# A change to a kernel

A Trainium2 kernel in raw Bass. Each change is traced through the code before it is run; then its result is given, and at the end why.

## The inputs

From the reference program:

~~~python
kernel_name = 'mk_hybrid_d1_jaxref_r8_379b2b'
~~~

The reference program's inputs, by name, type and shape:

~~~text
L0_attn_a_x: float32 [4, 512, 128]
L0_attn_a_Wq: float32 [128, 128]
L0_attn_a_Wk: float32 [128, 128]
L0_attn_a_Wv: float32 [128, 128]
L0_attn_a_Wo: float32 [128, 128]
L0_attn_a_bo: float32 [128]
L0_attn_b_A: float32 [256, 16]
L0_attn_b_Bm: float32 [256, 16]
L0_attn_b_Cm: float32 [16, 256]
L0_attn_b_Dv: float32 [256]
L0_attn_b_W_dt: float32 [256, 1]
L0_attn_b_conv_w: float32 [256, 1, 3]
L0_attn_b_W_in: float32 [512, 128]
L0_attn_b_W_out: float32 [128, 256]
L0_ffn_Wg: float32 [8, 128]
L0_ffn_bg: float32 [8]
L0_ffn_bias: float32 [8]
L0_ffn_W1: float32 [8, 512, 128]
L0_ffn_b1: float32 [8, 512]
L0_ffn_W2: float32 [8, 128, 512]
L0_ffn_b2: float32 [8, 128]
L0_ffn_Ws1: float32 [512, 128]
L0_ffn_bs1: float32 [512]
L0_ffn_Ws2: float32 [128, 512]
L0_ffn_bs2: float32 [128]
~~~

## The kernel

This version passes the check below. Parts that the changes do not touch are left out, as marked.

~~~python
from contextlib import ExitStack
import numpy as np
import concourse.bass as bass
from concourse import mybir
ALU = mybir.AluOpType
ACT = mybir.ActivationFunctionType
AX = mybir.AxisListType
F32 = mybir.dt.float32
F16 = mybir.dt.float16
I32 = mybir.dt.int32
BF16 = mybir.dt.bfloat16
P = 128
D = 128
B = 4
L = 512
TT = L // P
# ... lines 17 to 23 stand in the diff
C = F // P
N = 16
# ... lines 26 to 31 left out
HP = H // 2
PAIRS = B * HP
QUADS = PAIRS // 2
MAX_UNITS = ((0, 1), (2,), (3,))
# ... lines 36 to 43 stand in the diff
HALVES = ((0, 3), (1, 2))
Q = 4
PIECES = 8
PIECE = X * F // PIECES
PRODUCTS = [(0, 0), (1, 0), (0, 1)]
ORDER = [E] + list(range(E))
GATE_PAD = 16
# ... lines 51 to 63 stand in the diff
TOP = 2.0 ** 14
EXPONENT = 0x7F800000
TINY = 2.0 ** -60
RING = 3
# ... lines 68 to 100 left out
GROUPS = (0, 4, 13, 26, NT)
EXPERTS = (0, 13, 26, NT)
IN_RANGE = "a tile's expert is a count of at most E, its rows lie below E + 1 lists"
BIAS_ROWS = 3 * E * C
# ... lines 105 to 114 left out
NEAR = 2
# ... lines 116 to 125 left out
NORMS = 8
# ... lines 127 to 185 left out
def count_of(unit):
    return HOMES[unit][1]
# ... lines 188 to 194 stand in the diff
        def sem(name):
            return ctx.enter_context(nc.semaphore(name))
        ps = ctx.enter_context(nc.psum_tensor("ps", [P, 8, 512], F32))
# ... lines 198 to 213 left out
        neg_eye = sb("neg_eye", [P, 2, P], BF16)
        mask_qk = sb("mask_qk", [P, 2, P], BF16)
        mask_kq = sb("mask_kq", [P, 2, P], BF16)
        ones = sb("ones", [2, P])
        minus_half = sb("minus_half", [P, TT])
# ... lines 219 to 221 left out
        x_all = sb("x_all", [P, B, TT, D])
# ... lines 223 to 239 left out
        rope_c = sb("rope_c", [P, TT, 2 * D])
        rope_s = sb("rope_s", [P, TT, 2 * D])
        q_words = sb("q_words", [P, 4096])
        k_words = sb("k_words", [P, 2048])
        parts = q_words[:, 0:1536].bitcast(BF16).rearrange("p (n k l) -> p n k l", n=PARTS, k=2)
        qk_rows = q_words[:, 1536:3584].rearrange("p (k s l) -> p k s l", k=2, s=2)
        cos, sin = (k_words[:, L * i:L * (i + 1)] for i in range(2))
        max_words = sb("max_words", [P, 2, 2, TT])
        max_rows = sb("max_rows", [4 * TT, 2, P], BF16)
        v_flat = sb("v_tok", [P, 2 * TT * HP * VS + VW])
        v_tok = v_flat[:, 0:2 * TT * HP * VS].rearrange("p (a t g w) -> p a t g w", a=2, t=TT, g=HP)
        fold = sb("fold", [P, Q * VW])
        heads_arena = sb("heads_arena", [P, 8192])
        kT, q1T = (heads_arena[:, 4096 * i:4096 * (i + 1)].bitcast(BF16).rearrange("p (b a l) -> p b a l", b=2, a=HP)
                   for i in range(2))
        probs = sb("probs", [P, 2, 2, PROBS])
        weighed = sb("weighed", [P, L])
        rec = sb("rec", [P, TT, Q])
        att = sb("att", [P, TT, D])
        attT = sb("attT", [P, L])
# ... lines 260 to 281 left out
        tops = sb("tops", [P, 4])
        bounds = sb("bounds", [P, 4])
# ... lines 284 to 291 left out
        def part(t, at, shape, dt=F32):
# ... lines 293 to 298 left out
        which = part(weighed, 7 * NT, [NT, C], BF16)
# ... lines 300 to 329 left out
        decay, step = (q_words[0:N, 3072 + L * i:3072 + L * (i + 1)] for i in range(2))
# ... lines 331 to 348 left out
        slot_free = [sem(f"slot_free{s}") for s in range(RING)]
        x_loaded = [sem(f"x_loaded{b}") for b in range(B)]
        consts_in = sem("consts_in")
        ident_in = sem("ident_in")
        ffn_in = sem("ffn_in")
        scan_in = sem("scan_in")
        pads_set = sem("pads_set")
# ... lines 356 to 360 left out
        tops_found = sem("tops_found")
        bounds_ready = sem("bounds_ready")
# ... lines 363 to 365 left out
        var_ready = sem("var_ready")
        rstd_ready = sem("rstd_ready")
        xna_ready = sem("xna_ready")
        ident16_ready = sem("ident16_ready")
# ... lines 370 to 376 stand in the diff
        max_copied = sem("max_copied")
        max_placed = [sem(f"max_placed{i}") for i in range(2)]
# ... lines 379 to 387 left out
        zeroed = sem("zeroed")
# ... lines 389 to 423 left out
        far_combined = sem("far_combined")
        xnT_ready = sem("xnT_ready")
# ... lines 426 to 434 stand in the diff
        scan_loads = [(a_mat, a_in), (bm, bm_in), (cm, cm_in), (wdt, wdt_in), (conv, conv_in),
                      ]
        fills = []
        for r in range(FFNS):
            fills += [(r, i, i * B * L + j * FILL_ROWS * P, FILL_ROWS * P) for i in range(E) for j in range(B * L // (FILL_ROWS * P))]
            fills += [(r, i, E * B * L + (i - E) * P, P) for i in range(E, FILLS)]
# ... lines 441 to 463 left out
        def slot_of(unit):
            return TURN[unit] % RING
        def bank(unit, k=0):
            return 2 * slot_of(unit) + k
        def filled(unit):
            return TURN[unit] // RING + 1
        def half_bank(n):
            return ps[:, Q2_BANK, (n % 2) * (L // 2):(n % 2 + 1) * (L // 2)].bitcast(BF16)
        @block.sync
        def _(sp):
# ... lines 474 to 529 stand in the diff
            sp.dma_start(b1e, b1e_in).then_inc(late_in, 16)
            sp.dma_start(dv_rows, dv_in).then_inc(late_in, 16)
            def tiles(r):
# ... lines 533 to 536 left out
                def weights_from(s):
                    end = min([g for g in GROUPS if g > s])
                    weights_at.extend(numbers(weight_row[0:1, s:end], E * P))
                def rows_from(s):
                    end = min([g for g in GROUPS if g > s])
# ... lines 542 to 562 left out
                for b in range(B):
                    sp.wait_ge(scattered[b], 16 * 2 * TT * (r + 1))
# ... lines 565 to 575 left out
                for q in range(YT):
                    sp.wait_ge(y_stored[q], 16 * len(range(q, (r + 1) * NT, YT)))
                for m in range(NEAR * TT):
# ... lines 579 to 584 stand in the diff
                sp.dma_start(out_dram[m // TT][:, m % TT], x_all[:, m // TT, m % TT]).then_inc(out_stored, 16)
            sp.wait_ge(out_stored, 16 * B * TT)
        @block.gpsimd
        def _(pool):
            def inverse_root(n):
                pool.wait_ge(var_ready, n + 1)
# ... lines 591 to 597 stand in the diff
            nc.gpsimd.memset(ones[:], 1.0)
            nc.gpsimd.memset(route[:], 1.0)
            nc.gpsimd.memset(score[:], -1.0)
# ... lines 601 to 607 stand in the diff
                                        ALU.add).then_inc(bias_added, 1)
            steps = [0]
            def link(ins):
# ... lines 611 to 649 stand in the diff
                norms[0] += 1
            def root_and_shift(n):
                inverse_root(n)
# ... lines 653 to 657 left out
            def combine(b):
                for t in range(TT):
                    pool.wait_ge(gathered[b * TT + t], 16)
                at = 2 * (b - NEAR)
# ... lines 662 to 667 left out
            def bias_table():
                pool.wait_ge(scales_ready, 1)
                pool.wait_ge(late_in, 80)
                rows = slice(0, BIAS_ROWS)
                scaled, rest = (bias_tmp[rows, i * P:(i + 1) * P] for i in range(2))
                high, low = bias_parts[rows, 0, :], bias_parts[rows, 1, :]
# ... lines 674 to 683 left out
            def split_rows(r, b):
# ... lines 685 to 690 left out
                high, low = (xrow_of(r, b)[:, :, k * D:(k + 1) * D] for k in range(2))
                link(nc.gpsimd.tensor_copy(high, xf_of(r, b)))
                nc.gpsimd.tensor_tensor(low, xf_of(r, b), high, ALU.subtract).then_inc(rows_ready, 1)
            def scatter(r, b):
# ... lines 695 to 700 left out
                for t in range(TT):
                    for k in range(2):
# ... lines 703 to 705 left out
                        nc.gpsimd.indirect_dma_start(rows_dram[r].ap(), bass.IndirectOffsetOnAxis(ap=idx[:, r, b, t, k:k + 1], axis=0),
                                                     xrow_words_of(r, b)[:, t, :].bitcast(I32), None).then_inc(scattered[b], 16)
            def tiles(r):
                def store(s):
# ... lines 710 to 713 left out
                    nc.gpsimd.indirect_dma_start(y_dram.ap(), bass.IndirectOffsetOnAxis(ap=goes_to[:, n % AT_GO:n % AT_GO + 1], axis=0),
# ... lines 715 to 718 left out
                next_root()
# ... lines 720 to 726 stand in the diff
            for b in range(1, B):
# ... lines 728 to 738 left out
            root_and_shift(last_norm)
# ... lines 740 to 745 stand in the diff
            root_and_shift(last_norm + 2)
# ... lines 747 to 753 left out
        def _(act):
# ... lines 755 to 767 stand in the diff
                    act.wait_ge(pv_made, n - 1)
                size = sum(L - P * j for j in PROB_UNITS[u])
                nc.scalar.activation(probs[:, n % 2, :, PROB_AT[u]:PROB_AT[u] + size], ps[:, of:of + 2, 0:size],
                                     ACT.Exp).then_inc(slot_free[slot_of(("T", n, u))], 1)
            def take_weighed(g):
                act.wait_ge(pv_made, 2 * g + 2)
                nc.scalar.copy(weighed[:], ps[:, PV_BANK, :]).then_inc(weighed_ready, 1)
            def pre_tokens(a):
                of = take(("xn", a))
                nc.scalar.copy(xnT[:], ps[:, of, :]).then_inc(slot_free[slot_of(("xn", a))], 1)
# ... lines 778 to 790 stand in the diff
                of = take(("v", a))
                for q in range(2):
                    ins = nc.scalar.copy(v_tok[:, a % 2, :, :, 2 * VW * q:2 * VW * q + HD].rearrange("p t (g h) d -> p (t g) h d", h=2),
                                         ps[:, of, :].rearrange("p (g q h d) -> p q g h d", q=2, h=2, d=HD)[:, q])
                ins.then_inc(slot_free[slot_of(("v", a))], 1)
            def post_tokens(a):
                of = take(("at", a))
                nc.scalar.copy(attT[:], ps[:, of, :]).then_inc(slot_free[slot_of(("at", a))], 1)
            def take_high_weights(k, piece):
                raw, parts, scale = ((w1_raw, w1, up_scale), (w2_raw, w2, down_scale))[k]
                if k == 0 and piece == 0:
# ... lines 802 to 815 stand in the diff
                if n >= 2 and n % 2 == 0:
# ... lines 817 to 821 left out
                if n in XN_IN:
                    pre_tokens(XN_IN[n])
                if n in Q_IN:
                    pre_queries(Q_IN[n])
                if n in K_IN:
# ... lines 827 to 834 stand in the diff
            def scan_constants():
                of = take2(("wa",))
                nc.scalar.copy(wa[:], ps[0:N, of, 0:1]).then_inc(bank_free[of], 1)
                of = take2(("sw",))
                nc.scalar.copy(step_w[:], ps[:, of, 0:STEP_AT + N]).then_inc(bank_free[of], 1)
            def tokens_T(b):
# ... lines 841 to 843 left out
                nc.scalar.copy(xnT2[:, b % 2, :], ps[:, of, :]).then_inc(bank_free[of], 1)
            def tokens_T_high(b):
                of = take2(("gx", 1, b))
                act.wait_ge(x16_ready, B + b - 1)
                nc.scalar.copy(xnT2[:, b % 2, :], ps[:, of, :]).then_inc(xnT_ready, 1)
# ... lines 849 to 852 left out
            def apply(n, src, to, ready):
                act.wait_ge(shift_ready, n - 2 * B + 1)
                for t in range(TT):
                    nc.scalar.activation(to[:, t, :], src[:, t, :], ACT.Identity, bias=shift[:, n % NORMS, t:t + 1],
                                         scale=rstd[:, n % NORMS, t:t + 1]).then_inc(ready, 1)
# ... lines 858 to 1030 left out
        def _(pe):
# ... lines 1032 to 1037 left out
            def pre_tokens(a):
                to = give(("xn", a))
                for t in range(TT):
                    pe.wait_ge(xna_ready, a * TT + t + 1)
                    mm = pe.transpose(ps[:, to, t * P:(t + 1) * P], xn[:, t, :], ident[:])
                mm.then_inc(slot_full[slot_of(("xn", a))], 1)
            def pre_rows(a, name):
                to = give((name, a))
                read_by(("xn", a))
                at = 2 * D * ("q", "k").index(name)
                for i in range(2):
                    mm = pe.matmul(ps[:, to + i, :], wqkv[:, at + i * D:at + (i + 1) * D], xnT[:], start=True, stop=True)
                mm.then_inc(slot_full[slot_of((name, a))], 1)
            def pre_values(a):
# ... lines 1052 to 1055 left out
                mm.then_inc(slot_full[slot_of(("v", a))], 1)
            def scores(n, u):
# ... lines 1058 to 1064 stand in the diff
                    for h in range(2):
                        rows = slice(W2 * h, W2 * h + MAX_AT)
                        pe.matmul(ps[:, to + h, o:o + keys], q1T[rows, a % 2, p, t * P:(t + 1) * P],
                                  kT[rows, a % 2, p, 0:keys], start=True, stop=False)
                    for r in range(2):
                        for h in range(2):
                            rows = slice(W2 * h, W2 * h + W2)
# ... lines 1072 to 1074 left out
                mm.then_inc(slot_full[slot_of(("S", n, u))], 1)
# ... lines 1076 to 1080 left out
                             ident16[:]).then_inc(max_turned, 1)
            def scores_T(n, u):
# ... lines 1083 to 1089 stand in the diff
                    for h in range(2):
                        rows = slice(W2 * h, W2 * h + MAX_AT + 2)
                        pe.matmul(ps[:, to + h, o:o + size], kT[rows, a % 2, p, j * P:(j + 1) * P],
                                  q1T[rows, a % 2, p, j * P:L], start=True, stop=False)
                    for r in range(2):
                        for h in range(2):
                            rows = slice(W2 * h, W2 * h + W2)
# ... lines 1097 to 1099 left out
                mm.then_inc(slot_full[slot_of(("T", n, u))], 1)
            def weigh_values(n):
# ... lines 1102 to 1109 left out
                at = {j: PROB_AT[u] + sum(L - P * i for i in PROB_UNITS[u] if i < j) for u in range(3) for j in PROB_UNITS[u]}
# ... lines 1111 to 1132 left out
            def project(a):
# ... lines 1134 to 1137 left out
                mm.then_inc(slot_full[slot_of(("wo", a))], 1)
            def warm_up(products):
                zeros = weighed[:].bitcast(BF16)
                for _ in range(products):
                    pe.matmul(ps[:, Q2_BANK, :], zeros[:, 0:P], zeros[:, 0:L], start=True, stop=True, skip_group_check=True)
            pe.wait_ge(warm_ready, 1)
            warm_up(4)
            pe.wait_ge(x_loaded[0], 16)
            warm_up(3)
            pe.wait_ge(ident_in, 16)
# ... lines 1148 to 1165 stand in the diff
                for u in range(3):
                    scores(n, u)
            turn_max(0)
            for n in range(PAIRS):
                a, p = divmod(n, HP)
                ahead = n + 2 < PAIRS
# ... lines 1172 to 1210 left out
            def full(unit, mm):
                mm.then_inc(bank_full[bank_of(unit)], 1)
# ... lines 1213 to 1507 left out
        def _(dve):
# ... lines 1509 to 1515 left out
            pre_link = Links(pre_step)
            core_link = Links(core_step)
            post_link = Links(post_step)
            def take(unit):
                dve.wait_ge(slot_full[slot_of(unit)], filled(unit))
                return bank(unit)
            measured = [0]
            def norm_stats(src, link, scale=1.0, of_tiles=False, minus=False):
                at = measured[0] % NORMS
                measured[0] += 1
                if not of_tiles:
                    for t in range(TT):
                        ins = nc.vector.bn_stats(stats[:, t, :], src[:, t, :])
                    link(ins)
                mean_e, sq_e, mean_o, sq_o = (stats[:, :, i] for i in (1, 2, 4, 5))
                nc.vector.tensor_tensor(mean_sum[:], mean_e, mean_o, ALU.add)
                nc.vector.tensor_tensor(mean_dif[:], mean_e, mean_o, ALU.subtract)
                link(nc.vector.scalar_tensor_tensor(sq_sum[:], sq_e, D * EPS, sq_o, ALU.add, ALU.add))
                nc.vector.tensor_scalar(mean[:, at], mean_sum[:], -0.5 if minus else 0.5, None, ALU.mult)
                link(nc.vector.scalar_tensor_tensor(mean_dif[:], mean_dif[:], 0.25 / scale ** 2, mean_dif[:], ALU.mult, ALU.mult))
                nc.vector.scalar_tensor_tensor(var_eps[:, at], sq_sum[:], 1.0 / (D * scale ** 2), mean_dif[:], ALU.mult,
                                               ALU.add).then_inc(var_ready, 1)
            def norm_apply(n, src, to, ready):
                dve.wait_ge(rstd_ready, n + 1)
# ... lines 1540 to 1560 stand in the diff
                for t in MAX_UNITS[u]:
                    keys = P * (t + 1)
# ... lines 1563 to 1565 left out
                ins.then_inc(slot_free[slot_of(("S", n, u))], 1)
            def split_max(n):
                for u in range(3):
                    dve.wait_ge(slot_free[slot_of(("S", n, u))], filled(("S", n, u)))
                halves = max_words[:, n % 2].bitcast(BF16).rearrange("p h (t w) -> p h t w", w=2)
                nc.vector.tensor_tensor(halves[:, :, :, 0], max_words[:, n % 2], halves[:, :, :, 1], ALU.subtract).then_inc(split_done, 1)
# ... lines 1572 to 1578 stand in the diff
                of = take(("w", g))
                if q == 0 and a >= 1:
                    dve.wait_ge(slot_full[slot_of(("at", a - 1))], filled(("at", a - 1)))
                sums = ps[:, of, 0:TT * Q * VW].rearrange("p (t h w) -> p t h w", t=TT, h=Q)
                core_link(nc.vector.reciprocal(rec[:], sums[:, :, :, HD]))
                nc.vector.tensor_tensor(att[:, :, Q * q * HD:Q * (q + 1) * HD].rearrange("p t (h d) -> p t h d", h=Q),
                                        sums[:, :, :, 0:HD], rec[:].unsqueeze(3).broadcast_to([P, TT, Q, HD]),
                                        ALU.mult).then_inc(slot_free[slot_of(("w", g))], 1)
            def attention_post(a):
                of = take(("wo", a))
                dve.wait_ge(bias_added, a + 1)
                nc.vector.tensor_tensor(x_all[:, a].rearrange("p t d -> p (t d)"), ps[:, of, :],
                                        x_all[:, a].rearrange("p t d -> p (t d)"),
                                        ALU.add).then_inc(slot_free[slot_of(("wo", a))], 1)
# ... lines 1593 to 1608 left out
            def take_low_weights(k, piece):
                raw, parts, scale = ((w1_raw, w1, up_scale), (w2_raw, w2, down_scale))[k]
                raw, high, low = (piece_of(t, piece) for t in (raw, parts[:, 0], parts[:, 1]))
                dve.wait_ge(high_ready, k * PIECES + piece + 1)
                nc.vector.scalar_tensor_tensor(low, raw, scale[:], high, ALU.mult,
                                               ALU.subtract).then_inc(low_ready, 1)
# ... lines 1615 to 1639 left out
            def next_apply(src, to, ready):
                norm_apply(norms[0], src, to, ready)
                norms[0] += 1
            def tokens(b):
# ... lines 1644 to 1657 stand in the diff
                row_max(0, u)
            split_max(0)
# ... lines 1660 to 1664 left out
            for n in range(PAIRS):
# ... lines 1666 to 1677 left out
                if n in XN_IN:
# ... lines 1679 to 1698 stand in the diff
            for b in range(B - 1):
                tokens(b)
            def tokens_split(b):
                dve.wait_ge(bank_free[bank_of(("gx", 0, b))], count_of(("gx", 0, b)))
                high, low = (x16T4[:, b, v, :] for v in range(2))
                post_link(nc.vector.tensor_copy(high, xnT2[:, b % 2, :]))
                nc.vector.tensor_tensor(low, xnT2[:, b % 2, :], high, ALU.subtract).then_inc(x16_ready, 1)
            def tokens_low(b):
                dve.wait_ge(bank_free[bank_of(("gx", 1, b))], count_of(("gx", 1, b)))
                nc.vector.tensor_tensor(x16T[:, b % 2, 1, :], xnT2[:, b % 2, :], x16T[:, b % 2, 0, :], ALU.subtract).then_inc(x16_ready, 1)
# ... lines 1709 to 1728 left out
            def last_rows_low():
                dve.wait_ge(last_high_ready, 1)
                high, low = (xrow_of(1, B - 1)[:, :, v * D:(v + 1) * D] for v in range(2))
                nc.vector.tensor_tensor(low, xf_of(1, B - 1), high, ALU.subtract).then_inc(last_rows_ready, 1)
            def place(r, b):
                g = r * B + b
                if b == 0:
                    post_link(nc.vector.tensor_copy(filled_rows[:], grids[:, BASE_AT:BASE_AT + E]))
                of = take2(("gr", r, b))
                earlier = ps[:, of, 0:(TT + 1) * E].rearrange("p (t e) -> p t e", e=E)
                post_link(nc.vector.tensor_tensor(rows_of[:], earlier[:, 0:TT], filled_rows[:].unsqueeze(1).broadcast_to([P, TT, E]),
                                                  ALU.add))
                nc.vector.tensor_tensor(filled_rows[:], earlier[:, TT], filled_rows[:], ALU.add).then_inc(bank_free[of], 1)
                post_link(nc.vector.tensor_tensor(rows_of[:], rows_of[:], sel[:], ALU.mult))
                nc.vector.tensor_reduce(two_rows[:, :, 1], rows_of[:], AX.X, ALU.max)
                post_link(nc.vector.tensor_reduce(row_sum[:], rows_of[:], AX.X, ALU.add))
                post_link(nc.vector.tensor_tensor(two_rows[:, :, 0], row_sum[:], two_rows[:, :, 1], ALU.subtract))
                if r == 1 and b >= 2:
                    dve.wait_ge(scattered[b - 2], 16 * 2 * TT * 2)
                nc.vector.tensor_copy(xrow_words_of(r, b)[:, :, D], two_rows[:, :, 1])
                nc.vector.tensor_copy(xrow_words_of(r, b)[:, :, D + 1], grids[:, TOK_AT + b * TT:TOK_AT + (b + 1) * TT])
                nc.vector.tensor_copy(idx[:, r, b], two_rows[:]).then_inc(idx_ready, 1)
                post_link(nc.vector.tensor_tensor(of_row[:], rows_of[:].unsqueeze(2).broadcast_to([P, TT, 2, E]),
                                                  two_rows[:].unsqueeze(3).broadcast_to([P, TT, 2, E]), ALU.is_equal))
                post_link(nc.vector.tensor_tensor(of_row[:], of_row[:], route[:, :, 0:E].unsqueeze(2).broadcast_to([P, TT, 2, E]),
                                                  ALU.mult))
                post_link(nc.vector.tensor_reduce(wts_raw[:], of_row[:], AX.X, ALU.add))
                post_link(nc.vector.tensor_scalar(wts[:, r, b], wts_raw[:], down_back[:], None, ALU.mult))
# ... lines 1757 to 1856 left out
            def scan_conv(b):
                for c in range(2):
                    dve.wait_ge(centre_ready, b * 2 + c + 1)
                    ins = nc.vector.scalar_tensor_tensor(xcv[:, b % 2, c, 1:L], ps[:, bank_of(("xc", b, c)), 0:L - 1], conv[:, c, 0:1],
                                                         xcv[:, b % 2, c, 1:L], ALU.mult, ALU.add)
                post_link(ins)
                for c in range(2):
                    of = bank_of(("xc", b, c))
                    ins = nc.vector.scalar_tensor_tensor(xcv[:, b % 2, c, 0:L - 1], ps[:, of, 1:L], conv[:, c, 2:3],
# ... lines 1866 to 1968 left out
def shape_constants():
    inv_freq = (1.0 / np.float32(10000.0) ** (np.arange(0, HD, 2, dtype=np.float32) / np.float32(HD))).astype(np.float32)
    ang = np.arange(L, dtype=np.float32)[:, None] * inv_freq[None, :]
    cos = np.repeat(np.cos(ang), 2, axis=-1)
    sin = np.repeat(np.sin(ang), 2, axis=-1) * np.where(np.arange(HD) % 2 == 0, -1.0, 1.0)
    def table(a):
        return np.tile(np.repeat(a.T, HP, 0), (2, 1)).astype(np.float32)
    def halves(a):
        return np.tile(a.reshape(2, W2, P).transpose(1, 0, 2), (2, 1, 1)).astype(mybir.dt.np(BF16))
    later = np.arange(P)[None, :] > np.arange(P)[:, None]
    rows = np.arange(P)
# ... lines 1980 to 1989 left out
    for i in range(FILLS):
        grids[:, FILL_AT + D + 2 * i] = ROWS
        grids[:, FILL_AT + D + 2 * i + 1] = 2 + P * i + rows
    return {
        "grids": grids, "counts": np.stack([later, np.ones((P, P))], 1).astype(mybir.dt.np(BF16)),
        "cos": table(cos), "sin": table(sin),
        "fold": np.tile(np.eye(Q * VW, dtype=np.float32).reshape(2, 2, VW, Q * VW).transpose(1, 0, 2, 3).reshape(Q * VW, Q * VW), (2, 1)),
# ... lines 1997 to 2003 stand in the diff
    swapped = rows[:, np.arange(HD) ^ 1]
    return rows.ravel(), swapped.ravel()
def kernel(**inputs):
# ... lines 2007 to 2013 left out
    arrays = {
# ... lines 2015 to 2034 left out
        "b1e": np.tile(a["L0_ffn_b1"].reshape(E * C, P), (3, 1)),
# ... lines 2036 to 2047 left out
~~~

## The check

Each version is built for the chip and then run in the instruction-level simulator with its race detector on. The run must end, and the outputs must be finite and agree with the reference within bounds. A version can fail by a data race, a semaphore race, a deadlock, NaN or inf, wrong values, a read of memory that it has not written, or a refusal by the build. The simulator fills memory that was never written with NaN and refuses most reads of bytes that still belong to an earlier tile.

## Change 1, to the kernel above

~~~diff
--- before.py
+++ after.py
@@ -17,7 +17,7 @@
 H = 16
 HD = D // H
 W2 = 64
-MAX_AT = 6 * HD
+MAX_AT = W2 - 2
 E = 8
 X = E + 1
 F = 512
@@ -36,8 +36,8 @@
 PROB_UNITS = ((0,), (1,), (2, 3))
 PROB_AT = (0, L, 2 * L - P)
 PROBS = sum(L - P * j for j in range(TT))
-STATS_IN = {0: 3, 1: 11}
-TOPS_TO = [0, 2, 5, 8, 11, 14, 15] + [16] * (PAIRS - 6)
+STATS_IN = {0: 2, 7: 3}
+TOPS_TO = [0, 0, 0, 2, 5, 8, 11, 14, 15] + [16] * (PAIRS - 8)
 OW = 32
 VW = 16
 VS = 2 * VW + HD + 1
@@ -51,13 +51,14 @@
 Q_SLOTS = ((0, 2, 4), (1, 3), (5,))
 K_SLOTS = ((0, 3, 5), (1, 2), (4,))
 PARTS = len(Q_SLOTS)
-PLACINGS = 4 * 6
-XN_IN = {0: 1, 6: 2, 14: 3}
-Q_IN = {1: 1, 7: 2, 15: 3}
-K_IN = {1: 1, 8: 2, 16: 3}
-V_IN = {2: 1, 9: 2, 17: 3}
-SLOTS_IN = {4: (1, 0), 5: (1, 1), 6: (1, 2), 12: (2, 0), 13: (2, 1), 14: (2, 2), 20: (3, 0), 21: (3, 1), 22: (3, 2)}
+PLACINGS = [(part, k, slot) for part in range(PARTS) for k in range(2) for slot in (Q_SLOTS, K_SLOTS)[k][part]]
+XN_IN = {0: 1, 2: 2, 10: 3}
+Q_IN = {0: 1, 3: 2, 11: 3}
+K_IN = {1: 1, 4: 2, 12: 3}
+V_IN = {1: 1, 9: 2, 17: 3}
+SLOTS_IN = {4: (1, 0, 6), 5: (1, 6, 12), **{8 * b - 6 + i: (b, 3 * i, 3 * i + 3) for b in (2, 3) for i in range(4)}}
 FILL_ROWS = 4
+EARLY_FILLS = 2 * PAIRS - len(SLOTS_IN)
 FFN_LINKS = 7
 SCAN_LINKS = 9
 X_SCALE = 2.0 ** 12
@@ -188,7 +189,7 @@
 def hybrid_block_kernel(nc, x_in, wqkv_in, wo_in, bo_in, w1_in, b1_in, w2_in, b2_in, wg_in, gate_rows_in,
                         a_in, bm_in, cm_in, dv_in, wdt_in, conv_in, win_in, win_rows_in, wout_in, b1e_in, grids_in,
                         counts_in,
-                        cos_in, sin_in, fold_in, ident_dram, neg_eye_in, mask_qk_in, mask_kq_in, minus_in, out):
+                        cos_in, sin_in, fold_in, ident_dram, neg_eye_in, mask_qk_in, mask_kq_in, out):
     with ExitStack() as ctx:
         def sb(name, shape, dt=F32):
             return ctx.enter_context(nc.sbuf_tensor(name, shape, dt))
@@ -370,7 +371,11 @@
         warm_ready = sem("warm_ready")
         wqkv_in_place = sem("wqkv_in_place")
         q_parts = sem("q_parts")
-        k_parts = sem("k_parts")
+        first_k_parts = sem("first_k_parts")
+        first_step = sem("first_step")
+        parts_ready = sem("parts_ready")
+        heads_set = sem("heads_set")
+        tables_in = sem("tables_in")
         placed = sem("placed")
         split_done = sem("split_done")
         max_turned = sem("max_turned")
@@ -426,9 +431,7 @@
         out_stored = sem("out_stored")
         x_dram = x_in.rearrange("b (t p) d -> b p t d", p=P)
         out_dram = out.rearrange("b (t p) d -> b p t d", p=P)
-        minus_rows = minus_in.unsqueeze(1).broadcast_to([2, 2 * HP, L])
-        attn_loads = [(cos, cos_in), (sin, sin_in), (kT[MAX_AT:MAX_AT + 2].rearrange("p b a l -> p (b a) l"), minus_rows),
-                      (kT[W2 + MAX_AT:W2 + MAX_AT + 2].rearrange("p b a l -> p (b a) l"), minus_rows), (fold, fold_in), (neg_eye, neg_eye_in), (mask_qk, mask_qk_in),
+        attn_loads = [(fold, fold_in), (neg_eye, neg_eye_in), (mask_qk, mask_qk_in),
                       (mask_kq, mask_kq_in), (wo, wo_in), (bo, bo_in)]
         ffn_loads = [(wg, wg_in), (gate_rows, gate_rows_in), (w1_raw, w1_in),
                      (b1, b1_in), (w2_raw, w2_in), (b2, b2_in), (grids, grids_in), (counts, counts_in)]
@@ -474,56 +477,56 @@
             sp.dma_start(x_all[:, 0], x_dram[0]).then_inc(x_loaded[0], 16)
             sp.dma_start(ident[:], ident_dram).then_inc(ident_in, 16)
             sp.dma_start(wqkv[:], wqkv_in).then_inc(wqkv_in_place, 16)
+            sp.dma_start(cos, cos_in).then_inc(tables_in, 16)
+            sp.dma_start(sin, sin_in).then_inc(tables_in, 16)
+            sp.dma_start(x_all[:, 1], x_dram[1]).then_inc(x_loaded[1], 16)
             for dst, src in attn_loads:
                 sp.dma_start(whole(dst), src).then_inc(consts_in, 16)
-            sp.dma_start(x_all[:, 1], x_dram[1]).then_inc(x_loaded[1], 16)
-            def place(b, k, part, slot):
-                to = (q1T, kT)[k]
-                for h in range(2):
-                    at = W2 * h + HD * slot
-                    sp.dma_start(to[at:at + HD, b % 2], parts[W2 * h:W2 * h + W2, part, k, :]).then_inc(placed, 16)
-            for part in range(PARTS):
+            def place(b, part, k, slot):
+                sp.dma_start((q1T, kT)[k][slot::HD, b % 2], parts[:, part, k, :]).then_inc(placed, 16)
+            sp.wait_ge(heads_set, 2)
+            for k in range(2):
+                sp.wait_ge((q_parts, first_k_parts)[k], 1)
+                for slot in (Q_SLOTS, K_SLOTS)[k][0]:
+                    place(0, 0, k, slot)
+            for part in range(1, PARTS):
                 sp.wait_ge(q_parts, part + 1)
                 for slot in Q_SLOTS[part]:
-                    place(0, 0, part, slot)
+                    place(0, part, 0, slot)
             for b in (2, 3):
                 sp.dma_start(x_all[:, b], x_dram[b]).then_inc(x_loaded[b], 16)
             for dst, src in scan_loads:
                 sp.dma_start(whole(dst), src).then_inc(scan_in, 16)
-            sp.wait_ge(ffn_in, 16 * len(ffn_loads))
             def place_max(n):
                 a, p = divmod(n, HP)
                 sp.wait_ge(max_copied, n + 1)
-                for h in range(2):
-                    for w in range(2):
-                        at, of = W2 * h + MAX_AT + w, 2 * TT * h + w
-                        sp.dma_start(q1T[at:at + 1, a % 2, p, :].rearrange("w (t k) -> w t k", t=TT),
-                                     max_rows[of:of + 2 * TT - 1:2, n % 2, :].unsqueeze(1)).then_inc(max_placed[n % 2], 16)
+                for w in range(2):
+                    sp.dma_start(q1T[MAX_AT + w::W2, a % 2, p, :].rearrange("h (t k) -> h t k", t=TT),
+                                 max_rows[w::2, n % 2, :]).then_inc(max_placed[n % 2], 16)
             def fill(r, i, start, rows):
                 of = grids[:, FILL_AT + 2 * i:FILL_AT + 2 * i + ROW // 2].bitcast(I32)
                 sp.dma_start(rows_dram[r].ap()[start:start + rows, :].rearrange("(n p) d -> p n d", p=P),
                              of.unsqueeze(1).broadcast_to([P, rows // P, ROW // 2])).then_inc(zeroed, 16)
-            def place_third(b, third):
-                placings = [(part, k, slot) for part in range(PARTS) for k in range(2) for slot in (Q_SLOTS, K_SLOTS)[k][part]]
-                for part, k, slot in placings[4 * third:4 * third + 4]:
-                    sp.wait_ge(k_parts, PARTS * b + part + 1)
-                    place(b, k, part, slot)
+            def place_some(b, start, end):
+                sp.wait_ge(heads_set, 4)
+                for part, k, slot in PLACINGS[start:end]:
+                    sp.wait_ge(parts_ready, PARTS * (b - 1) + part + 1)
+                    place(b, part, k, slot)
             of_parts = weights_dram.ap().rearrange("(x p) (w f) -> p w x f", p=P, w=2)
+            sp.wait_ge(ffn_in, 16 * len(ffn_loads))
             filled_to = 0
             for n in range(PAIRS):
                 place_max(n)
                 if n in SLOTS_IN:
-                    place_third(*SLOTS_IN[n])
-                elif n >= 1:
-                    for r, i, start, rows in fills[filled_to:filled_to + FILL_ROWS]:
-                        fill(r, i, start, rows)
-                    filled_to += FILL_ROWS
-            for r, i, start, rows in fills[filled_to:]:
-                fill(r, i, start, rows)
+                    place_some(*SLOTS_IN[n])
+                for r, i, start, rows in fills[filled_to:filled_to + (1 if n in SLOTS_IN else 2)]:
+                    fill(r, i, start, rows)
+                filled_to += 1 if n in SLOTS_IN else 2
+            assert filled_to == EARLY_FILLS
             sp.wait_ge(low_ready, PIECES)
             for w in range(2):
                 sp.dma_start(of_parts[:, w], w1[:, w]).then_inc(weights_stored, 16)
-            sp.wait_ge(k_parts, PARTS * B)
+            sp.wait_ge(parts_ready, PARTS * (B - 1))
             sp.dma_start(win, win_in).then_inc(late_in, 16)
             sp.dma_start(win_rows, win_rows_in).then_inc(late_in, 16)
             sp.dma_start(wout, wout_in).then_inc(late_in, 16)
@@ -579,6 +582,8 @@
                     sp.dma_start(yg[:, m // TT, m % TT], y_dram.ap()[SPARE + 2 * P * m:SPARE + 2 * P * (m + 1), :].rearrange("(p k) d -> p k d", k=2)
                                  ).then_inc(gathered[m], 16)
             tiles(0)
+            for r, i, start, rows in fills[EARLY_FILLS:]:
+                fill(r, i, start, rows)
             tiles(1)
             for m in range(1, B * TT, 2):
                 sp.wait_ge(combined, NEAR * TT + m + 1)
@@ -591,7 +596,10 @@
                 nc.gpsimd.tensor_tensor(rstd[:, n % NORMS], var_eps[:, n % NORMS], minus_half[:], ALU.pow).then_inc(rstd_ready, 1)
             nc.gpsimd.memset(minus_half[:], -0.5).then_inc(pads_set, 1)
             nc.gpsimd.memset(v_flat[:], 0.0).then_inc(pads_set, 1)
+            nc.gpsimd.memset(kT[:, 0].rearrange("p a l -> p (a l)"), -1.0).then_inc(heads_set, 1)
+            inverse_root(0)
             pool.wait_ge(pads_set, 2)
+            pool.wait_ge(xna_ready, TT)
             nc.gpsimd.memset(v_tok[:, :, :, :, HD:HD + 1], 1.0)
             nc.gpsimd.memset(v_tok[:, :, :, :, 2 * VW + HD:2 * VW + HD + 1], 1.0).then_inc(pads_set, 1)
             nc.gpsimd.memset(bias_rows[:].bitcast(I32), 0)
@@ -601,7 +609,6 @@
             nc.gpsimd.memset(taken[:], -1.0)
             nc.gpsimd.memset(step_inner[:, :, 0:STEP_AT], 0.0)
             nc.gpsimd.memset(step_inner[:, :, STEP_AT:], 1.0 / ED).then_inc(pads_set, 1)
-            inverse_root(0)
             def add_bias(a):
                 pool.wait_ge(xna_ready, (a + 1) * TT)
                 nc.gpsimd.tensor_tensor(x_all[:, a], x_all[:, a], bo[:].unsqueeze(1).broadcast_to([P, TT, D]),
@@ -611,39 +618,41 @@
                 steps[0] += 1
                 ins.then_inc(pool_step, 1)
                 pool.wait_ge(pool_step, steps[0])
-            def rope(a, of):
-                pool.wait_ge(slot_free[slot_of(("k", a))], filled(("k", a)))
-                many = of.stop - of.start
-                plain, swapped = (qk_rows[:, of, i, :] for i in range(2))
-                x, rest = (t.rearrange("p t d -> p (t d)").rearrange("p (k l) -> p k l", k=2)[:, of] for t in (rope_c[:], rope_s[:]))
-                high, middle, low = (parts[:, i, of, :] for i in range(PARTS))
-                if a >= 1:
-                    pool.wait_ge(slot_free[slot_of(("q", a))], filled(("q", a)))
-                nc.gpsimd.tensor_tensor(x, plain, cos.unsqueeze(1).broadcast_to([P, many, L]), ALU.mult)
-                link(nc.gpsimd.tensor_tensor(rest, swapped, sin.unsqueeze(1).broadcast_to([P, many, L]), ALU.mult))
+            def rope(a):
+                for name in ("q", "k"):
+                    pool.wait_ge(slot_free[slot_of((name, a))], filled((name, a)))
+                plain, swapped = (qk_rows[:, :, i, :] for i in range(2))
+                x, rest = (t.rearrange("p t d -> p (t d)").rearrange("p (k l) -> p k l", k=2) for t in (rope_c[:], rope_s[:]))
+                high, middle, low = (parts[:, i] for i in range(PARTS))
+                done = PARTS * (a - 1)
+                nc.gpsimd.tensor_tensor(x, plain, cos.unsqueeze(1).broadcast_to([P, 2, L]), ALU.mult)
+                link(nc.gpsimd.tensor_tensor(rest, swapped, sin.unsqueeze(1).broadcast_to([P, 2, L]), ALU.mult))
                 link(nc.gpsimd.tensor_tensor(x, x, rest, ALU.add))
-                if a >= 1:
-                    pool.wait_ge(placed, 16 * PLACINGS * a)
-                nc.gpsimd.tensor_copy(high, x).then_inc(k_parts, 1)
-                pool.wait_ge(k_parts, PARTS * a + 1)
+                pool.wait_ge(placed, 16 * len(PLACINGS) * a)
+                nc.gpsimd.tensor_copy(high, x).then_inc(parts_ready, 1)
+                pool.wait_ge(parts_ready, done + 1)
                 link(nc.gpsimd.tensor_tensor(rest, x, high, ALU.subtract))
-                nc.gpsimd.tensor_copy(middle, rest).then_inc(k_parts, 1)
-                pool.wait_ge(k_parts, PARTS * a + 2)
-                nc.gpsimd.tensor_tensor(low, rest, middle, ALU.subtract).then_inc(k_parts, 1)
-                pool.wait_ge(k_parts, PARTS * a + 3)
+                nc.gpsimd.tensor_copy(middle, rest).then_inc(parts_ready, 1)
+                pool.wait_ge(parts_ready, done + 2)
+                nc.gpsimd.tensor_tensor(low, rest, middle, ALU.subtract).then_inc(parts_ready, 1)
+                pool.wait_ge(parts_ready, done + 3)
+            pool.wait_ge(q_parts, PARTS)
+            pool.wait_ge(first_k_parts, PARTS)
+            inverse_root(1)
+            nc.gpsimd.memset(kT[:, 1].rearrange("p a l -> p (a l)"), -1.0).then_inc(heads_set, 1)
+            nc.gpsimd.memset(q1T[:, 1].rearrange("p a l -> p (a l)").bitcast(I32), 0).then_inc(heads_set, 1)
             pool.wait_ge(consts_in, 16 * len(attn_loads))
-            rope(0, slice(1, 2))
             add_bias(0)
-            inverse_root(1)
-            for a in range(1, B):
-                add_bias(a)
-                rope(a, slice(0, 2))
-                if a + 1 < B:
-                    inverse_root(a + 1)
-                if a == 1:
-                    pool.wait_ge(tops_found, 1)
-                    nc.gpsimd.partition_all_reduce(bounds[:, 0:3], tops[:, 0:3], P,
-                                                   bass.bass_isa.ReduceOp.max).then_inc(bounds_ready, 1)
+            inverse_root(2)
+            add_bias(1)
+            rope(1)
+            add_bias(2)
+            rope(2)
+            inverse_root(3)
+            pool.wait_ge(tops_found, 1)
+            nc.gpsimd.partition_all_reduce(bounds[:, 0:3], tops[:, 0:3], P, bass.bass_isa.ReduceOp.max).then_inc(bounds_ready, 1)
+            add_bias(3)
+            rope(3)
             norms = [B]
             def next_root():
                 inverse_root(norms[0])
@@ -720,7 +729,7 @@
             for b in range(B - 1):
                 split_rows(0, b)
             bias_table()
-            pool.wait_ge(zeroed, 16 * len(fills))
+            pool.wait_ge(zeroed, 16 * EARLY_FILLS)
             next_root()
             scatter(0, 0)
             split_rows(0, 3)
@@ -740,6 +749,7 @@
             split_rows(1, 0)
             residual(2)
             root_and_shift(last_norm + 1)
+            pool.wait_ge(zeroed, 16 * len(fills))
             scatter(1, 0)
             split_rows(1, 1)
             residual(3)
@@ -755,13 +765,19 @@
             def take(unit):
                 act.wait_ge(slot_full[slot_of(unit)], filled(unit))
                 return bank(unit)
-            def place_first_keys():
-                for part in range(PARTS):
-                    act.wait_ge(k_parts, part + 1)
+            def cast(of, part):
+                nc.scalar.copy(parts[:, part, of, :], (rope_c, rope_s)[part][:].rearrange("p t d -> p (t d)")[:, of * L:(of + 1) * L]
+                               ).then_inc((q_parts, first_k_parts)[of], 1)
+            def first_parts():
+                for part in range(2):
+                    for of in range(2):
+                        act.wait_ge(first_step, 2 * part + of + 1)
+                        cast(of, part)
+                act.wait_ge(heads_set, 2)
+                for part in range(1, PARTS):
+                    act.wait_ge(first_k_parts, part + 1)
                     for slot in K_SLOTS[part]:
-                        for h in range(2):
-                            at = W2 * h + HD * slot
-                            nc.scalar.dma_start(kT[at:at + HD, 0], parts[W2 * h:W2 * h + W2, part, 1, :]).then_inc(placed, 16)
+                        nc.scalar.dma_start(kT[slot::HD, 0], parts[:, part, 1, :]).then_inc(placed, 16)
             def exps(n, u):
                 of = take(("T", n, u))
                 if u == 0 and n >= 2:
@@ -778,13 +794,13 @@
             def pre_queries(a):
                 of = take(("q", a))
                 if a >= 2:
-                    act.wait_ge(k_parts, PARTS * a)
+                    act.wait_ge(parts_ready, PARTS * (a - 1))
                 nc.scalar.activation(qk_rows[:, 0].rearrange("p s l -> p (s l)"), ps[:, of:of + 2, :].rearrange("p a l -> p (a l)"),
                                      ACT.Identity, scale=1.0 / HD).then_inc(slot_free[slot_of(("q", a))], 1)
             def pre_keys(a):
                 of = take(("k", a))
-                if a >= 1:
-                    act.wait_ge(k_parts, PARTS * a)
+                if a >= 2:
+                    act.wait_ge(parts_ready, PARTS * (a - 1))
                 nc.scalar.copy(qk_rows[:, 1].rearrange("p s l -> p (s l)"),
                                ps[:, of:of + 2, :].rearrange("p a l -> p (a l)")).then_inc(slot_free[slot_of(("k", a))], 1)
             def pre_values(a):
@@ -802,14 +818,14 @@
                     act.wait_ge(scales_ready, 1)
                 raw, high = piece_of(raw, piece), piece_of(parts[:, 0], piece)
                 nc.scalar.activation(high, raw, ACT.Identity, scale=scale[:]).then_inc(high_ready, 1)
-            act.wait_ge(x_loaded[0], 16)
+            act.wait_ge(warm_ready, 1)
+            nc.scalar.activation(attT[:, 0:1], weighed[:, 0:1], ACT.Exp)
+            pre_tokens(0)
+            first_parts()
             for dst, src in ffn_loads:
                 nc.scalar.dma_start(whole(dst), src).then_inc(ffn_in, 16)
-            pre_tokens(0)
-            pre_keys(0)
             act.wait_ge(pads_set, 3)
             pre_values(0)
-            place_first_keys()
             for n in range(PAIRS):
                 a, p = divmod(n, HP)
                 exps(n, 0)
@@ -827,8 +843,8 @@
                     pre_keys(K_IN[n])
                 if n in V_IN:
                     pre_values(V_IN[n])
-                if 11 <= n < 27:
-                    take_high_weights((n - 11) // PIECES, (n - 11) % PIECES)
+                if 13 <= n < 29:
+                    take_high_weights((n - 13) // PIECES, (n - 13) % PIECES)
             def take2(unit):
                 act.wait_ge(bank_full[bank_of(unit)], count_of(unit))
                 return bank_of(unit)
@@ -1058,7 +1074,7 @@
                 a, p = divmod(n, HP)
                 to = give(("S", n, u))
                 if u == 0 and p == 0:
-                    pe.wait_ge(placed, 16 * PLACINGS * (a + 1))
+                    pe.wait_ge(placed, 16 * len(PLACINGS) * (a + 1))
                 o = 0
                 for t in MAX_UNITS[u]:
                     keys = P * (t + 1)
@@ -1083,7 +1099,7 @@
                 a, p = divmod(n, HP)
                 to = give(("T", n, u))
                 if u == 0:
-                    pe.wait_ge(max_placed[n % 2], 64 * (n // 2 + 1))
+                    pe.wait_ge(max_placed[n % 2], 32 * (n // 2 + 1))
                 o = 0
                 for j in PROB_UNITS[u]:
                     size = L - P * j
@@ -1148,18 +1164,18 @@
             pe.wait_ge(var_ready, 1)
             warm_up(3)
             pre_tokens(0)
+            warm_up(5)
             pe.wait_ge(wqkv_in_place, 16)
             pre_rows(0, "q")
             pre_rows(0, "k")
             pre_values(0)
             pe.wait_ge(consts_in, 16 * len(attn_loads))
-            warm_up(3)
-            for part in range(PARTS):
-                pe.wait_ge(q_parts, part + 1)
+            for step in range(4):
+                pe.wait_ge(first_step, step + 1)
                 warm_up(4)
-            for part in range(PARTS):
-                pe.wait_ge(k_parts, part + 1)
-                warm_up(4)
+            for of in (q_parts, first_k_parts):
+                pe.wait_ge(of, PARTS)
+                warm_up(6)
             pe.wait_ge(ident16_ready, 1)
             pe.wait_ge(pads_set, 4)
             for n in range(2):
@@ -1540,21 +1556,23 @@
                 for t in range(TT):
                     nc.vector.tensor_scalar(to[:, t, :], src[:, t, :], mean[:, n % NORMS, t:t + 1], rstd[:, n % NORMS, t:t + 1],
                                             ALU.subtract, ALU.mult).then_inc(ready, 1)
-            def rope_queries():
-                of = take(("q", 0))
-                x, rest = (t.rearrange("p t d -> p (t d)")[:, 0:L] for t in (rope_c[:], rope_s[:]))
-                high, middle, low = (parts[:, i, 0, :] for i in range(PARTS))
-                nc.vector.scalar_tensor_tensor(x, ps[:, of, :], 1.0 / HD, cos, ALU.mult, ALU.mult)
-                nc.vector.scalar_tensor_tensor(rest, ps[:, of + 1, :], 1.0 / HD, sin, ALU.mult, ALU.mult
-                                               ).then_inc(slot_free[slot_of(("q", 0))], 1)
-                dve.wait_ge(slot_free[slot_of(("q", 0))], filled(("q", 0)))
-                pre_link(nc.vector.tensor_tensor(x, x, rest, ALU.add))
-                nc.vector.tensor_copy(high, x).then_inc(q_parts, 1)
-                dve.wait_ge(q_parts, 1)
-                pre_link(nc.vector.tensor_tensor(rest, x, high, ALU.subtract))
-                nc.vector.tensor_copy(middle, rest).then_inc(q_parts, 1)
-                dve.wait_ge(q_parts, 2)
-                nc.vector.tensor_tensor(low, rest, middle, ALU.subtract).then_inc(q_parts, 1)
+            def rope_first():
+                x, rest = (t.rearrange("p t d -> p (t d)").rearrange("p (k l) -> p k l", k=2) for t in (rope_c[:], rope_s[:]))
+                ready = (q_parts, first_k_parts)
+                for k, name in enumerate(("q", "k")):
+                    of = take((name, 0))
+                    scale = (1.0 / HD, 1.0)[k]
+                    nc.vector.scalar_tensor_tensor(x[:, k], ps[:, of, :], scale, cos, ALU.mult, ALU.mult)
+                    nc.vector.scalar_tensor_tensor(rest[:, k], ps[:, of + 1, :], scale, sin, ALU.mult, ALU.mult
+                                                   ).then_inc(slot_free[slot_of((name, 0))], 1)
+                    dve.wait_ge(slot_free[slot_of((name, 0))], filled((name, 0)))
+                    nc.vector.tensor_tensor(x[:, k], x[:, k], rest[:, k], ALU.add).then_inc(first_step, 1)
+                for k in range(2):
+                    dve.wait_ge(ready[k], 1)
+                    nc.vector.tensor_tensor(rest[:, k], x[:, k], parts[:, 0, k, :], ALU.subtract).then_inc(first_step, 1)
+                for k in range(2):
+                    dve.wait_ge(ready[k], 2)
+                    nc.vector.tensor_tensor(parts[:, 2, k, :], rest[:, k], parts[:, 1, k, :], ALU.subtract).then_inc(ready[k], 1)
             def row_max(n, u):
                 a, p = divmod(n, HP)
                 of, o = take(("S", n, u)), 0
@@ -1572,7 +1590,7 @@
             def copy_max(n):
                 dve.wait_ge(max_turned, n + 1)
                 if n >= 2:
-                    dve.wait_ge(max_placed[n % 2], 64 * (n // 2))
+                    dve.wait_ge(max_placed[n % 2], 32 * (n // 2))
                 nc.vector.tensor_copy(max_rows[:, n % 2, :], half_bank(n)[0:4 * TT, 0:P]).then_inc(max_copied, 1)
             def divide(g):
                 a, q = divmod(g, 4)
@@ -1644,14 +1662,15 @@
                 next_apply(x_all[:, b], xf4[:, b], xf_ready)
             nc.vector.memset(weighed[:], 0.0).then_inc(warm_ready, 1)
             nc.vector.memset(ps[:, PV_BANK, :], 0.0).then_inc(pv_cleared, 1)
+            nc.vector.memset(q1T[:, 0].rearrange("p a l -> p (a l)").bitcast(I32), 0).then_inc(heads_set, 1)
             dve.wait_ge(x_loaded[0], 16)
             norm_stats(x_all[:, 0], pre_link)
             dve.wait_ge(ident_in, 16)
             nc.vector.tensor_copy(ident_f16[:], ident[:])
             nc.vector.tensor_copy(ident16[:], ident[:]).then_inc(ident16_ready, 1)
             norm_apply(0, x_all[:, 0], xn, xna_ready)
-            dve.wait_ge(consts_in, 16 * len(attn_loads))
-            rope_queries()
+            dve.wait_ge(tables_in, 32)
+            rope_first()
             dve.wait_ge(x_loaded[1], 16)
             norm_stats(x_all[:, 1], pre_link)
             for u in range(3):
@@ -1679,20 +1698,20 @@
                     norm_apply(XN_IN[n], x_all[:, XN_IN[n]], xn, xna_ready)
                 if a >= 1 and p == 2:
                     attention_post(a - 1)
-                if n == STATS_IN.get(a):
-                    dve.wait_ge(x_loaded[a + 2], 16)
-                    norm_stats(x_all[:, a + 2], pre_link)
+                if n in STATS_IN:
+                    dve.wait_ge(x_loaded[STATS_IN[n]], 16)
+                    norm_stats(x_all[:, STATS_IN[n]], pre_link)
                 for piece in range(TOPS_TO[n], TOPS_TO[n + 1]):
                     find_tops(piece // PIECES, piece % PIECES)
-                if n == 6:
+                if n == 8:
                     join_tops()
-                if n == 9:
+                if n == 11:
                     set_bounds()
-                if n == 10:
+                if n == 12:
                     set_scales()
-                if 12 <= n < 28:
-                    take_low_weights((n - 12) // PIECES, (n - 12) % PIECES)
-                if n == 28:
+                if 14 <= n < 30:
+                    take_low_weights((n - 14) // PIECES, (n - 14) % PIECES)
+                if n == 30:
                     scan_weights()
             for b in range(B - 1):
                 norm_stats(x_all[:, b], core_link, X_SCALE)
@@ -1997,7 +2016,6 @@
         "ident": np.eye(P, dtype=np.float32),
         "neg_eye": halves(NEG_ROOT * np.eye(P)),
         "mask_qk": halves(-NEG_ROOT * later), "mask_kq": halves(-NEG_ROOT * later.T),
-        "minus": np.full((2, L), -1, mybir.dt.np(BF16)),
     }
 def row_orders():
     rows = np.arange(D).reshape(HP, 2, HD).transpose(1, 2, 0)
~~~

### Trace

1. The hunks, in order.
   - Constants: `MAX_AT` 48 to 62, `STATS_IN`, `TOPS_TO`; then `PLACINGS`, `XN_IN`..`SLOTS_IN`, `EARLY_FILLS`.
   - Signature and `attn_loads`: the `minus` input goes.
   - Semaphores: `k_parts` is replaced by `first_k_parts`, `first_step`, `parts_ready`, `heads_set`, `tables_in`.
   - SP: tables loaded apart, strided `place`, two-DMA `place_max`, fewer early fills, the rest after `tiles(0)`.
   - Pool: `kT` memset, `inverse_root(0)` moved up, whole-batch `rope`, `q1T`/`kT` half 1 memsets, new order, two `zeroed` waits.
   - ACT: casts and first key placings, dummy Exp, later loads and weights.
   - PE: new counts and warm-ups. DVE: `rope_first`, `q1T` memset, shifted steps. Host: `minus` removed.

2. Is the strided layout right? `(q1T, kT)[k][slot::HD, b % 2]` has 16 partitions (slot, slot+8, .., slot+120) by 8 by 512; the source is 128 by 512. Source row 64h+8d+g goes to row 64h+8d+slot, pair g, which keeps d as the contraction index. Slots 0..5 leave residues 6 and 7. There `kT` is -1 and `q1T` is 0, so rows 6, 7, .., 54, 55 add zero. Rows 62 and 63 carry the maximum, and `scores` stops at 62 rows while `scores_T` takes 64. The arithmetic holds. Partitions step only in dim 0, as the Trainium skill's DMA page requires.

3. `place_max`: `q1T[MAX_AT + w::W2]` gives rows 62+w and 126+w, each 4 by 128. `max_rows[w::2]` gives rows 8h+2t+w in (h, t) order. Two DMAs give 32, matching `32 * (n // 2 + 1)` on PE and `32 * (n // 2)` on DVE.

4. `placed` counts: Q slots 6 plus K slots 6 make 12 placings. Batch 0: SP places q part 0 (3), k part 0 (3), q parts 1 and 2 (3); ACT places k parts 1 and 2 (3). The total is 12, so 192, as PE waits. `SLOTS_IN` covers 0..6 and 6..12 for batch 1, and four triples at n=10..13 and n=18..21 for the others. All 12 are covered each time.

5. Can a placing overwrite live heads? Batch 2 reuses half 0 at n=10, behind `max_copied` >= 11. That needs the maxima of pair 10, two pairs beyond the last batch-0 pair ahead of any such score. The exact PE line placing `scores_T(7)` before `turn_max(10)` is left out; the printed `ahead = n + 2` fits that order.

6. Does the initial head split order itself? DVE writes `x[:, k]` and increments `first_step` (1, 2). ACT's `cast(of, 0)` waits for these and increments `q_parts` / `first_k_parts` to 1. DVE waits 1, writes `rest`, `first_step` 3, 4; ACT casts part 1, ready 2; DVE waits 2 and writes part 2, ready 3. Each same-engine read on DVE passes through an ACT wait. `rope(1)` on Pool is behind both counts at 3, so `rope_c` and `rope_s` are free. `cos` and `sin` are behind `tables_in` 32. This closes.

7. `heads_set`: value 2 needs Pool's `kT[:, 0]` memset and DVE's `q1T[:, 0]` memset. Pool's second increment follows `q_parts` 3, which DVE issues after its own memset, so value 2 is unambiguous. Batch 1 waits 4.

8. Deadlock around Pool's new order? `inverse_root(2)` needs the statistics at DVE n=0; `add_bias(2)` needs `xna_ready` 12, from DVE n=2. `rope(2)` needs ACT n=3 and 4 and SP n=5. `inverse_root(3)` needs DVE n=7; the reduction needs tops at n=8; DVE asks for its bounds at n=11 and for root 3 at n=10. ACT at n=3 needs `parts_ready` 3, from `rope(1)`, which needs ACT n=0 and 1. No cycle appears in the printed lines.

9. Fills: 22 pairs issue 2 and 10 issue 1, giving 54 = `EARLY_FILLS`, so the assert holds. Whether 54 contains every r=0 fill depends on `FILLS`, which is left out. Fills are r=0 first, and any `FILLS` up to 30 suffices. The later fills follow `tiles(0)`, which waits for `scattered`, so they cannot satisfy the 54 wait. `scatter(1, 0)` waits for all.

10. The shifted weight steps: tops end at n=8 with 16 pieces, then join 8, bounds 11, scales 12, high 13..28, low 14..29. Each producer precedes its consumer. `TOPS_TO` has 9 + 24 = 33 entries, as needed.

11. Pool's opening now reads:
   `memset(minus_half[:], -0.5).then_inc(pads_set, 1)`, memset of `v_flat`, memset of `kT[:, 0]`, `inverse_root(0)`, and only then `pool.wait_ge(pads_set, 2)`.
   `inverse_root(0)` waits `var_ready` 1 and then reads `minus_half[:]` as the exponent of `ALU.pow`. Before the change the `pads_set` 2 wait stood ahead of it, covering both `minus_half` and `v_flat`. Is there another path from the memset's completion to the read?

12. `var_ready` 1 comes from DVE after `x_loaded[0]`, an SP DMA at the start. The printed DVE lines before it are memsets, that wait and `norm_stats`, whose links are DVE's own. Neither waits on `pads_set` or anything else from Pool. `heads_set` is incremented by Pool but not waited on by Pool. So no semaphore orders the write of `minus_half` before its read.

13. Does queue order alone serve? The Trainium skill's GPSIMD page says completion gates what waits on the semaphore and does not hold back the next Pool instruction. It also says a core starts its share of N+1 after finishing its share of N, so on the chip the same-partition value would likely be right. A detector going by semaphores still has two unordered accesses. The surrounding code waits for exactly such pairs on Pool: `link` between `x`, `rest` and their sum, a `parts_ready` wait between `high` and its reader, and `pads_set` 2 between the `v_flat` memset and the `v_tok` memset over it. This pair has lost its wait.

14. Remaining places: the dummy Exp writes `attT[:, 0:1]` long before `post_tokens`, with PE round trips between. `weighed` is zeroed before `warm_ready`. PSUM inputs of `rope_first` are one per instruction. These close.

15. Forecast: values, counts and waits elsewhere hold up. The one access pair without an ordering edge is `minus_half`, written and read on Pool with the completion wait now behind the read. It is met at the first norm on every schedule. The likely failure is a reported data race; the doubt is whether the detector accepts Pool's own instruction order.

Verdict before the run: it fails with a data race (chance of passing: 33 in 100).

### Result

The version failed with a data race.

~~~text
RaceCondition: Single-core race (core 0)
READ(minus_half) without proper synchronization with prior op WRITE(minus_half) which is Pool instruction #5, but this READ is only synchronized with Pool instructions through #4.
Prior Instruction I-1732 :  PL Memset out=[dt.float32@minus_half_set:[[4, 128], [1, 4]]] mode=Const constant=3204448256  update:S[pads_set]++1
Current Instruction I-1736 :  PL TensorTensor wait:S[var_ready]>=1 out=[dt.float32@rstd_set:[[32, 128], [1, 4]]] in=[dt.float32@var_eps_set:[[32, 128], [1, 4]], dt.float32@minus_half_set:[[4, 128], [1, 4]]] op=AluOpType.pow  update:S[rstd_ready]++1
~~~

## Trying a fix

Steps 11 to 13 found this fault: Pool instruction #5 is the `minus_half` memset, incrementing `pads_set`; the `ALU.pow` read in `inverse_root(0)` waits only for `var_ready` and is synchronized through #4. The existing `pads_set` 2 wait must precede that read.

~~~diff
--- before.py
+++ after.py
@@ -598,6 +598,6 @@
             nc.gpsimd.memset(v_flat[:], 0.0).then_inc(pads_set, 1)
             nc.gpsimd.memset(kT[:, 0].rearrange("p a l -> p (a l)"), -1.0).then_inc(heads_set, 1)
+            pool.wait_ge(pads_set, 2)
             inverse_root(0)
-            pool.wait_ge(pads_set, 2)
             pool.wait_ge(xna_ready, TT)
             nc.gpsimd.memset(v_tok[:, :, :, :, HD:HD + 1], 1.0)
~~~

The wait counts both earlier Pool increments, so the `minus_half` memset is complete before the first read, and every later `inverse_root` follows it too. The `v_tok` memsets stay behind the same wait. No count changes, and both increments are issued before the wait, so it cannot deadlock. The remaining risk is a second fault hidden behind this early one, likely in left-out lines that use the shifted schedule. Chance of passing: 77 in 100.

The patched version passed the check.

The pass confirms the cause, and no second fault appeared, so the feared one in left-out lines did not show; the patched version was not run on a chip. The patch cures the fault and keeps the change. In the cause, "must precede that read" is too strong for a wait of 2: the read needs only `minus_half` written. The wait also holds it for `v_flat`, whose memset stands ahead of the read in Pool's queue.

## Why change 1 failed

The deciding rule is the checker's, as its message states it: a read on the same engine needs synchronization with the prior write, beyond queue order. Before the change, the wait on `pads_set` stood ahead of `inverse_root(0)` and supplied it.

On a chip, the write and the read are on the same partitions, and the skill's GPSIMD page warns about partitions written by a different core, so harm there is not shown.

The trace in hindsight. The forecast was right. Steps 11 and 12 decided it: the `pads_set` wait behind the read, and `var_ready` coming from DVE without any Pool wait. The result settles the doubt of steps 13 and 15: the detector does not accept Pool's instruction order.

Step 6 is false in "Each same-engine read on DVE passes through an ACT wait": the add of `x[:, k]` and `rest[:, k]` is ordered by `dve.wait_ge(slot_free[slot_of((name, 0))], filled((name, 0)))`, a semaphore that DVE itself raises; the order still holds. Step 5 miscounts: batch 0 ends at pair 7, so pair 10 is three pairs beyond it, not two. No fault follows from either. Step 5 also rested on left-out PE lines beyond the printed `ahead = n + 2 < PAIRS`, step 9 on the left-out `FILLS`, and step 8 on the printed lines alone. The trace named no second fault, and the patched version showed none.

To carry over. When a Pool instruction is moved earlier past a `wait_ge`, list every operand it reads, constants such as `minus_half` included, and check that a completion wait for each write (for Pool's own writes, a wait or an explicit drain) still precedes it; a wait on another engine's semaphore covers a write that Pool itself made, such as `minus_half`, only if that engine had waited for the write before it raised the semaphore.
